# Ordering at the start of the ScalarE program in the expert selection stage, against the preceding attention layer's last output store

A Trainium2 kernel in raw Bass, reviewed for correctness before it was run.

## The reference

~~~python
import numpy as np
import jax
import jax.numpy as jnp
def _softmax(x, axis=-1):
    return jax.nn.softmax(x, axis=axis)
def _gelu(x):
    return jax.nn.gelu(x, approximate=True)
def _silu(x):
    return jax.nn.silu(x)
def _sigmoid(x):
    return jax.nn.sigmoid(x)
def _layernorm(x, axis=-1, eps=1e-05):
    m = jnp.mean(x, axis=axis, keepdims=True)
    v = jnp.var(x, axis=axis, keepdims=True)
    return (x - m) / jnp.sqrt(v + eps)
def _scatter_add(tgt, idx, src, axis=0):
    return tgt.at[idx].add(src)
def _segment_sum(src, seg, n):
    return jax.ops.segment_sum(src, seg, n)
kernel_name = 'mk_prb_d2_jaxref_r4_18b752'
def setup_inputs(seed: int=0):
    np.random.seed(seed)
    _w = jnp.asarray
    def _L0_attn_setup():
        import jax, jax.numpy as jnp
        import numpy as np
        DIM = 256
        N_HEADS = 16
        HEAD_DIM = DIM // N_HEADS
        D_LATENT = 64
        B, T = (1, 1024)
        key = jax.random.key(seed)
        ks = jax.random.split(key, 6)
        s = 0.02
        return {'x': jax.random.normal(ks[0], (B, T, DIM), dtype=jnp.float32), 'W_DKV': jax.random.normal(ks[1], (DIM, D_LATENT), dtype=jnp.float32) * s, 'W_UK': jax.random.normal(ks[2], (D_LATENT, DIM), dtype=jnp.float32) * s, 'W_UV': jax.random.normal(ks[3], (D_LATENT, DIM), dtype=jnp.float32) * s, 'W_UQ': jax.random.normal(ks[4], (DIM, DIM), dtype=jnp.float32) * s, 'W_O': jax.random.normal(ks[5], (DIM, DIM), dtype=jnp.float32) * s}
    _L0_attn_in = _L0_attn_setup()
    def _L0_ffn_setup():
        import jax, jax.numpy as jnp
        import numpy as np
        D_IN, D_HID = (256, 1024)
        def _ternary(key, shape):
            return jax.random.randint(key, shape, -1, 2).astype(jnp.float32)
        def _tlin(x, w, s):
            return jnp.einsum('bsi,oi->bso', x, w) * s
        key = jax.random.key(seed)
        ks = jax.random.split(key, 12)
        inv = lambda fan: 1.0 / np.sqrt(fan).astype(np.float32)
        return {'x': jax.random.normal(ks[0], (4, 512, D_IN), dtype=jnp.float32), 'w1_w': _ternary(ks[1], (D_HID, D_IN)), 'w1_s': jax.random.uniform(ks[2], (D_HID,), dtype=jnp.float32) * inv(D_IN), 'w2_w': _ternary(ks[3], (D_HID, D_IN)), 'w2_s': jax.random.uniform(ks[4], (D_HID,), dtype=jnp.float32) * inv(D_IN), 'h1_w': _ternary(ks[5], (D_HID, D_HID)), 'h1_s': jax.random.uniform(ks[6], (D_HID,), dtype=jnp.float32) * inv(D_HID), 'h2_w': _ternary(ks[7], (D_HID, D_HID)), 'h2_s': jax.random.uniform(ks[8], (D_HID,), dtype=jnp.float32) * inv(D_HID), 'w3_w': _ternary(ks[9], (D_IN, D_HID)), 'w3_s': jax.random.uniform(ks[10], (D_IN,), dtype=jnp.float32) * inv(D_HID)}
    _L0_ffn_in = _L0_ffn_setup()
    def _L1_attn_setup():
        import jax, jax.numpy as jnp
        import numpy as np
        DIM = 256
        HEADS = 16
        HEAD_DIM = DIM // HEADS
        NUM_FILTERS = 4
        NUM_TAPS = 101
        RES = 128
        def _fir_fft(c, sig):
            R = sig.shape[0]
            L = R + c.shape[0] - 1
            out = jnp.fft.ifft(jnp.fft.fft(sig, n=L) * jnp.fft.fft(c, n=L)).real
            return out[:R]
        key = jax.random.key(seed)
        ks = jax.random.split(key, 5)
        B, S = (2, 512)
        x = jax.random.normal(ks[0], (B, S, DIM), dtype=jnp.float32)
        Wqkv = jax.random.normal(ks[1], (3 * DIM, DIM), dtype=jnp.float32) * DIM ** (-0.5)
        Wout = jax.random.normal(ks[2], (DIM, DIM), dtype=jnp.float32) * DIM ** (-0.5)
        Wpos = jax.random.normal(ks[3], (HEADS, NUM_FILTERS), dtype=jnp.float32) * 0.5
        coeffs = jax.random.normal(ks[4], (NUM_FILTERS, NUM_TAPS), dtype=jnp.float32) * 0.05
        return {'x': x, 'Wqkv': Wqkv, 'Wout': Wout, 'Wpos': Wpos, 'coeffs': coeffs}
    _L1_attn_in = _L1_attn_setup()
    def _L1_ffn_setup():
        import jax, jax.numpy as jnp
        import numpy as np
        DM, NE, ES, ESZ = (256, 16, 4, 64)
        BATCH, SEQ = (8, 512)
        key = jax.random.key(seed)
        k = jax.random.split(key, 5)
        scale = 0.02
        return {'x': jax.random.normal(k[0], (BATCH, SEQ, DM), dtype=jnp.float32), 'controller': jax.random.normal(k[1], (DM, NE, ES), dtype=jnp.float32) * scale, 'f1': jax.random.normal(k[2], (DM, NE, ES, ESZ), dtype=jnp.float32) * scale, 'f2': jax.random.normal(k[3], (NE, ES, ESZ, DM), dtype=jnp.float32) * scale, 'bias': jax.random.normal(k[4], (NE, ES, ESZ), dtype=jnp.float32) * scale}
    _L1_ffn_in = _L1_ffn_setup()
    _d = {'L0_attn_x': _L0_attn_in['x'], 'L0_attn_W_DKV': _L0_attn_in['W_DKV'], 'L0_attn_W_UK': _L0_attn_in['W_UK'], 'L0_attn_W_UV': _L0_attn_in['W_UV'], 'L0_attn_W_UQ': _L0_attn_in['W_UQ'], 'L0_attn_W_O': _L0_attn_in['W_O'], 'L0_ffn_w1_w': _L0_ffn_in['w1_w'], 'L0_ffn_w1_s': _L0_ffn_in['w1_s'], 'L0_ffn_w2_w': _L0_ffn_in['w2_w'], 'L0_ffn_w2_s': _L0_ffn_in['w2_s'], 'L0_ffn_h1_w': _L0_ffn_in['h1_w'], 'L0_ffn_h1_s': _L0_ffn_in['h1_s'], 'L0_ffn_h2_w': _L0_ffn_in['h2_w'], 'L0_ffn_h2_s': _L0_ffn_in['h2_s'], 'L0_ffn_w3_w': _L0_ffn_in['w3_w'], 'L0_ffn_w3_s': _L0_ffn_in['w3_s'], 'L1_attn_Wqkv': _L1_attn_in['Wqkv'], 'L1_attn_Wout': _L1_attn_in['Wout'], 'L1_attn_Wpos': _L1_attn_in['Wpos'], 'L1_attn_coeffs': _L1_attn_in['coeffs'], 'L1_ffn_controller': _L1_ffn_in['controller'], 'L1_ffn_f1': _L1_ffn_in['f1'], 'L1_ffn_f2': _L1_ffn_in['f2'], 'L1_ffn_bias': _L1_ffn_in['bias']}
    _x0 = _d['L0_attn_x']
    _d['L0_attn_x'] = jax.random.normal(jax.random.fold_in(jax.random.key(seed), 1), (8, 512, 256), dtype=_x0.dtype)
    del _x0
    return _d
def reference(L0_attn_x, L0_attn_W_DKV, L0_attn_W_UK, L0_attn_W_UV, L0_attn_W_UQ, L0_attn_W_O, L0_ffn_w1_w, L0_ffn_w1_s, L0_ffn_w2_w, L0_ffn_w2_s, L0_ffn_h1_w, L0_ffn_h1_s, L0_ffn_h2_w, L0_ffn_h2_s, L0_ffn_w3_w, L0_ffn_w3_s, L1_attn_Wqkv, L1_attn_Wout, L1_attn_Wpos, L1_attn_coeffs, L1_ffn_controller, L1_ffn_f1, L1_ffn_f2, L1_ffn_bias):
    def _L0_attn_ref(x, W_DKV, W_UK, W_UV, W_UQ, W_O):
        import jax, jax.numpy as jnp
        import numpy as np
        DIM = 256
        N_HEADS = 16
        HEAD_DIM = DIM // N_HEADS
        D_LATENT = 64
        B, T = (1, 1024)
        b, t, d = x.shape
        h, hd = (N_HEADS, HEAD_DIM)
        c_kv = x @ W_DKV
        k = (c_kv @ W_UK).reshape(b, t, h, hd)
        v = (c_kv @ W_UV).reshape(b, t, h, hd)
        q = (x @ W_UQ).reshape(b, t, h, hd)
        scale = 1.0 / jnp.sqrt(jnp.asarray(hd, x.dtype))
        scores = jnp.einsum('bqhd,bkhd->bhqk', q, k) * scale
        causal = jnp.tril(jnp.ones((t, t), dtype=bool))
        scores = jnp.where(causal, scores, jnp.asarray(-jnp.inf, scores.dtype))
        probs = jax.nn.softmax(scores, axis=-1)
        ctx = jnp.einsum('bhqk,bkhd->bqhd', probs, v).reshape(b, t, d)
        return ctx @ W_O
    def _L0_ffn_ref(x, w1_w, w1_s, w2_w, w2_s, h1_w, h1_s, h2_w, h2_s, w3_w, w3_s):
        import jax, jax.numpy as jnp
        import numpy as np
        D_IN, D_HID = (256, 1024)
        def _ternary(key, shape):
            return jax.random.randint(key, shape, -1, 2).astype(jnp.float32)
        def _tlin(x, w, s):
            return jnp.einsum('bsi,oi->bso', x, w) * s
        h = jax.nn.silu(_tlin(x, w1_w, w1_s)) * _tlin(x, w2_w, w2_s)
        h = jax.nn.gelu(_tlin(h, h1_w, h1_s), approximate=False)
        h = jax.nn.gelu(_tlin(h, h2_w, h2_s), approximate=False)
        return _tlin(h, w3_w, w3_s)
    def _L1_attn_ref(x, Wqkv, Wout, Wpos, coeffs):
        import jax, jax.numpy as jnp
        import numpy as np
        DIM = 256
        HEADS = 16
        HEAD_DIM = DIM // HEADS
        NUM_FILTERS = 4
        NUM_TAPS = 101
        RES = 128
        def _fir_fft(c, sig):
            R = sig.shape[0]
            L = R + c.shape[0] - 1
            out = jnp.fft.ifft(jnp.fft.fft(sig, n=L) * jnp.fft.fft(c, n=L)).real
            return out[:R]
        B, S, D = x.shape
        scale = HEAD_DIM ** (-0.5)
        proto = jnp.linspace(0.0, 1.0, RES).astype(x.dtype)
        table = jax.vmap(_fir_fft, in_axes=(0, None))(coeffs, proto).T
        r = jnp.arange(S)
        rel = jnp.abs(r[None, :] - r[:, None]).astype(jnp.float32) / max(S - 1, 1)
        idx = jnp.clip(jnp.round(rel * (RES - 1)).astype(jnp.int32), 0, RES - 1)
        pos_feat = table[idx]
        pos_bias = jnp.einsum('ijf,hf->hij', pos_feat, Wpos)
        qkv = jnp.einsum('bsd,ed->bse', x, Wqkv)
        q, k, v = jnp.split(qkv, 3, axis=-1)
        q = q.reshape(B, S, HEADS, HEAD_DIM)
        k = k.reshape(B, S, HEADS, HEAD_DIM)
        v = v.reshape(B, S, HEADS, HEAD_DIM)
        logits = jnp.einsum('bihd,bjhd->bhij', q, k) * scale + pos_bias[None]
        attn = jax.nn.softmax(logits, axis=-1)
        out = jnp.einsum('bhij,bjhd->bihd', attn, v).reshape(B, S, D)
        return jnp.einsum('bsd,ed->bse', out, Wout)
    def _L1_ffn_ref(x, controller, f1, f2, bias):
        import jax, jax.numpy as jnp
        import numpy as np
        DM, NE, ES, ESZ = (256, 16, 4, 64)
        BATCH, SEQ = (8, 512)
        ne = controller.shape[1]
        d = x.shape[-1]
        grouped = x.reshape(x.shape[:-2] + (-1, ne, d))
        logits = jnp.einsum('...btd,des->...btes', grouped, controller)
        tie = jnp.linspace(0.0, 1e-06, ne, dtype=logits.dtype).reshape(ne, 1, 1)
        logits = logits + tie
        perm = (logits == jnp.max(logits, axis=-3, keepdims=True)).astype(x.dtype)
        sel = jnp.einsum('...btd,...btes->...besd', grouped, perm)
        inner = jax.nn.relu(jnp.einsum('...besd,desf->...besf', sel, f1) + bias)
        inter = jnp.einsum('...besf,esfd->...besd', inner, f2)
        out = jnp.einsum('...besd,...btes->...btd', inter, perm)
        return out.reshape(x.shape)
    x = L0_attn_x
    xn = _layernorm(x, axis=-1)
    x = x + _L0_attn_ref(xn, L0_attn_W_DKV, L0_attn_W_UK, L0_attn_W_UV, L0_attn_W_UQ, L0_attn_W_O) + _L0_ffn_ref(xn, L0_ffn_w1_w, L0_ffn_w1_s, L0_ffn_w2_w, L0_ffn_w2_s, L0_ffn_h1_w, L0_ffn_h1_s, L0_ffn_h2_w, L0_ffn_h2_s, L0_ffn_w3_w, L0_ffn_w3_s)
    xn = _layernorm(x, axis=-1)
    x = x + _L1_attn_ref(xn, L1_attn_Wqkv, L1_attn_Wout, L1_attn_Wpos, L1_attn_coeffs) + _L1_ffn_ref(xn, L1_ffn_controller, L1_ffn_f1, L1_ffn_f2, L1_ffn_bias)
    return x
_drawn_inputs = setup_inputs
def setup_inputs(seed=0):
    import zlib
    import numpy as np
    out = dict(_drawn_inputs(seed))
    spreads = {}
    factors = {}
    for name, (base, spread) in spreads.items():
        noise = np.random.default_rng([zlib.crc32(name.encode()), seed]).standard_normal(out[name].shape)
        drawn = base * np.exp(spread * noise) if base else spread * noise
        out[name] = jnp.asarray(drawn.astype(out[name].dtype))
    for name, factor in factors.items():
        out[name] = (out[name] * factor).astype(out[name].dtype)
    return out
~~~

## The kernel before

This version failed with a data race:

~~~text
RaceCondition: Single-core race (core 0)
WRITE(chosen) without proper synchronization with prior op READ(l1_out_sb) that updates l1_out_saved to 144, but this WRITE only waited on l1_out_saved >= 128 since its last clear or decrement (24 increments before that are not counted). The prior op is SDMA packets on HWDGE queue of Activation (qActDynamicHW) engines 0,1,2,3,4,5,6,7,8,9,10,11,12,13,14,15 (#15 on engine 0).
Prior Instruction I-9076 : ACT DMACopy wait:S[l1_out_ready]>=8 out=[dt.float32@attn1_set+917504:[[256, 128], [32768, 4], [1, 256]]] in=[dt.float32@l1_out_sb_set:[[1024, 128], [256, 4], [1, 256]]] queue=qActDynamicHW mode=Copy oob_is_err=True cce_op=AluOpType.bypass single_packet=False ant_dge_precooked=True  update:S[l1_out_saved]+=16
Current Instruction I-11464 : ACT Activation wait:S[s_sel_ps]>=2 out=[dt.float32@chosen_set+16384:[[32768, 128], [128, 128], [1, 4]]] in=[dt.float32@s_ps3_set:[[512, 128], [1, 64], [64, 2], [128, 4]], 0, 1, 0] func=ActivationFunctionType.Copy  update:S[s_copied]++1
~~~

Parts that the change does not touch are left out, as marked.

~~~python
from contextlib import ExitStack
import numpy as np
import concourse.bass as bass
from concourse import mybir
F32 = mybir.dt.float32
F32R = mybir.dt.float32r
BF16 = mybir.dt.bfloat16
ALU = mybir.AluOpType
ACT = mybir.ActivationFunctionType
AX_X = mybir.AxisListType.X
P = 128
B, T, D = 8, 512, 256
KD = D // P
TT = T // P
H, HD = 16, 16
PAIRS = H // 2
QUADS = H // 4
HROWS = P // 2
LATENT = 64
HID = 1024
KH = HID // P
NE, ES, ESZ = 16, 4, 64
E = NE * ES
GROUPS = B * T // NE
RES, TAPS = 128, 101
NEG = -1.0e30
MIN_N = 256
PARTS = ((0, 1), (1, 0), (0, 0))
EPS = 1.0e-5
UW = 2 * T - P
# ... lines 31 to 35 left out
def consts():
# ... lines 37 to 51 left out
    tie = np.tile(np.float32(1e-6) * step, (P, T // NE)).astype(np.float32)
# ... lines 53 to 68 left out
def latent_attention(nc, x_d, out_d, xh_d, xl_d, w, c, sems, front):
    with ExitStack() as ctx:
        def sb(name, shape, dt=F32):
            return ctx.enter_context(nc.sbuf_tensor(f"l0_{name}", shape, dt))
        tallies = []
        def sem(name, per=0, grant=0, unit=1):
            tallies.append(Tally(sems.enter_context(nc.semaphore(f"l0_{name}")), per, grant, unit))
            return tallies[-1]
        STEPS, LAG, RING = 32, 13, 4
# ... lines 78 to 102 left out
        slots = [ctx.enter_context(nc.psum_tensor(f"l0_slot{j}", [P, 2, T], F32)) for j in range(3)]
        m_bank, o_bank = (ctx.enter_context(nc.psum_tensor(f"l0_{n}", [P, T], F32)) for n in ("m_bank", "o_bank"))
# ... lines 105 to 129 left out
        STEADY = []
# ... lines 131 to 166 left out
        LAST_READ = {"score": a_max, "prob": p_exp, "x_turn": xt_full, "v": v_ready, "qk": qk_copied,
                     "heads_turn": mix_ready, "mix_turn": mt_full, "out": out_ready}
        READS = {"heads_turn": 2}
        USES = [e for e in STEADY if e[0] in LAST_READ]
# ... lines 171 to 574 left out
def biased_attention(nc, x_d, out_d, xh_d, xl_d, xn_d, w, c, sems, used, x_stored):
    with ExitStack() as ctx:
        def sb(name, shape, dt=F32):
            return ctx.enter_context(nc.sbuf_tensor(f"l1_{name}", shape, dt))
        tallies = []
        def sem(name, per=0, grant=0, unit=1):
            tallies.append(Tally(sems.enter_context(nc.semaphore(f"l1_{name}")), per, grant, unit))
            return tallies[-1]
        STEPS, LAG, RING, TAKEN = 32, 12, 4, 3
# ... lines 584 to 606 left out
        slots = [ctx.enter_context(nc.psum_tensor(f"l1_slot{j}", [P, 2, T], F32)) for j in range(3)]
        single, o_bank = (ctx.enter_context(nc.psum_tensor(f"l1_{n}", [P, T], F32)) for n in ("single", "o_bank"))
# ... lines 609 to 632 left out
    STEADY = []
# ... lines 634 to 661 left out
    LAST_READ = {"score": a_max, "prob": None, "v": v_ready, "out": out_ready,
                 "maxima": tops_ready, "x_turn": xl_ready, "qk": low_ready, "heads_turn": mix_ready, "mix_turn": ml_ready}
    PAIRED = [e for e in STEADY if e[0] in ("score", "prob", "v", "out")]
    SINGLE = [e for e in STEADY if e[0] in ("maxima", "x_turn", "qk", "heads_turn", "mix_turn")]
# ... lines 666 to 756 left out
    def open_weights(dve):
        for m, (name, dst) in enumerate((("q", wq), ("k", wk), ("v", wv), ("o", wo))):
            dve.wait_ge(w_high.sem, m + 1)
            dve.scalar_tensor_tensor(dst[:, 1], raw[name], HD ** -0.5 if name == "k" else 1.0,
                                     dst[:, 0].bitcast(F32), ALU.mult, ALU.subtract).then_inc(w_ready.sem, 1)
    opening_of = Opening()
    opening_of.sp, opening_of.pool, opening_of.act, opening_of.dve, opening_of.weights = \
        open_sp, open_pool, open_act, open_dve, open_weights
    next_opening = yield opening_of
    with nc.Block() as block:
        @block.sync
# ... lines 768 to 1078 left out
class Layers:
    NAMES = ("w1", "w2", "h1", "h2", "w3")
    def __init__(self, nc, ctx, tag, low_too):
        self.low_too, self.tallies = low_too, []
        def sem(name, per=0, grant=0, unit=1):
            self.tallies.append(Tally(ctx.enter_context(nc.semaphore(f"{tag}_{name}")), per, grant, unit))
# ... lines 1085 to 1252 left out
FULL_PASS = ExitStack()
class Front:
    CH, HALF = 1024, HID // 2
    WIDE = {"w1": HID, "w2": HID, "h1": HID, "h2": HID, "w3": D}
    DEEP = {"w1": KD, "w2": KD, "h1": KH, "h2": KH, "w3": KH}
    BLOCKS = [(m, half) for half in range(2) for m in ("w1", "w2")] + [(m, k) for m in ("h1", "h2") for k in range(KH)] + \
             [("w3", half) for half in range(2)]
    EARLY = 4
    def __init__(self, nc, ctx, sems, x_d, attn_d, xh_d, xl_d, out_d, w, c, lo_d, bias):
        def sb(name, shape, dt=F32):
            return ctx.enter_context(nc.sbuf_tensor(f"f_{name}", shape, dt))
# ... lines 1264 to 1307 left out
def layers(nc, x_d, attn_d, xh_d, xl_d, out_d, w, c, lo_d, bias, front, used):
    with ExitStack() as ctx:
        def sb(name, shape, dt=F32):
            return ctx.enter_context(nc.sbuf_tensor(f"f_{name}", shape, dt))
# ... lines 1312 to 1326 left out
        psum = [ctx.enter_context(nc.psum_tensor(f"f_ps{j}", [P, T], F32)) for j in range(8)]
# ... lines 1328 to 1330 left out
        PIECES = (("w1", 0), ("w2", 0), ("w3", 0), ("h1", 0), ("h1", 1), ("h2", 0), ("h2", 1))
# ... lines 1332 to 1360 left out
    STREAM = [(m, o) for o in range(KH) for m in ("w1", "w2")] + [("h1", o) for o in range(KH)] + \
# ... lines 1362 to 1509 left out
            dve.memset(worst[:], 0.0).then_inc(worst_done.sem, 1)
            dve.wait_ge(s_in.sem, 16 * 6)
            dve.tensor_scalar(t.gate_s[:], t.gate_s[:], 0.5, None, ALU.mult).then_inc(s_done.sem, 1)
            dve.wait_ge(s_done.sem, 1)
            dve.tensor_tensor(t.both_s[:], t.gate_s[:], t.both_s[:], ALU.mult).then_inc(s_done.sem, 1)
            dve.wait_ge(s_done.sem, 2)
            def compare(i, n):
                for u in ((0, 1), (2,), (3,), (4,), (5,), (6,), (), ())[n - 2 * KH]:
                    wide_ = piece_of(u, 0)[1]
                    dve.wait_ge(p_rounded.sem, p_rounded.at(u + 1, i))
                    dve.wait_ge(compared.sem, compared.at(2 * u, i))
                    if u == 0:
                        dve.wait_ge(worst_done.sem, worst_done.at(0, i))
                    pair = raw[:, u % 2, 0:wide_], rounded[:, 0:wide_].bitcast(F32)
                    for sign in range(2):
                        if sign:
                            dve.wait_ge(compared.sem, compared.at(2 * u + 1, i))
                        dve.sem_inc(held.sem, 1)
                        dve.tensor_tensor_reduce(junk[:, 0:wide_], pair[sign], pair[1 - sign], 1.0, 0.0,
                                                 ALU.subtract, ALU.max, peaks[:, sign, u:u + 1]).then_inc(compared.sem, 1)
                if n == 3 * KH - 2:
                    dve.wait_ge(compared.sem, compared.at(2 * len(PIECES), i))
                    dve.wait_ge(worst_done.sem, worst_done.at(0, i))
                    dve.tensor_tensor(worst[:], worst[:], peaks[:], ALU.max).then_inc(worst_done.sem, 1)
            def flag_beside(n):
                if KH <= n < 2 * KH:
                    compare(B - 1, n + KH)
                if n == 2 * KH - 1:
                    dve.wait_ge(worst_done.sem, worst_done.at(1, B - 1))
                    dve.tensor_reduce(worst_of[:], worst[:].rearrange("p a n -> p (a n)"), AX_X, ALU.max)\
                       .then_inc(found.sem, 1)
                if n == 2 * KH + 3:
                    dve.wait_ge(worst_ps.sem, 1)
                    dve.tensor_reduce(top_of[:], psum[0][0:1, 0:P], AX_X, ALU.max).then_inc(found.sem, 1)
                    dve.wait_ge(found.sem, 2)
                    dve.tensor_scalar(flag[:], top_of[:], 0.0, None, ALU.is_gt).then_inc(found.sem, 1)
            def rows_ahead():
                if_not_exact(dve, again_dve)
                opening.dve(dve)
            with dve.Fori(0, B - 1) as i:
                f.dve_batch(dve, i, t, lambda n: compare(i, n) if n >= 2 * KH else None)
            f.dve_batch(dve, B - 1, t, flag_beside, rows_ahead)
            opening.weights(dve)
        @block.tensor
        def _(pe):
            f.pe_batch(pe, 0, t, parts_there)
            with pe.Fori(1, B - 1) as i:
                f.pe_batch(pe, i, t, all_there)
            def table_beside(o):
                if o == 3:
                    table.first_product(pe)
                if o == 5:
                    table.products(pe)
                if o == KH - 1:
                    pe.wait_ge(table.ext_ready, 2)
                if o == 2 * KH + 2:
                    pe.wait_ge(found.sem, 1)
                    pe.transpose(psum[0][0:1, 0:P], worst_of[:], ident[:]).then_inc(worst_ps.sem, 1)
            f.pe_batch(pe, B - 1, t, all_there, table_beside)
            if_not_exact(pe, again_pe)
    yield
def skewed(eng, front, back):
    front(0, 0)
    for s in range(2):
        front(s + 1, (s + 1) % 2)
        back(s, s)
    with eng.Fori(1, B // 2 - 1) as i:
        for s in range(2):
            front(i * 2 + (s + 1), (s + 1) % 2)
            back(i * 2 + s, s)
    front(B - 1, 1)
    back(B - 2, 0)
    back(B - 1, 1)
def two_ahead(eng, ahead, middle, back):
    def next_of(b, s):
        return lambda: middle(b, s)
    def second_of(b, s):
        return lambda: ahead(b, s)
    def nothing():
        pass
    ahead(0, 0)
    middle(0, 0)
    ahead(1, 1)
    for s in range(2):
        back(s, s, next_of(s + 1, (s + 1) % 2), second_of(s + 2, s))
    with eng.Fori(1, B // 2 - 1) as i:
        for s in range(2):
            back(i * 2 + s, s, next_of(i * 2 + (s + 1), (s + 1) % 2), second_of(i * 2 + (s + 2), s))
    back(B - 2, 0, next_of(B - 1, 1), nothing)
    back(B - 1, 1, nothing, nothing)
def choose(nc, sel, xh_d, xl_d, xn_d, pt_d, controller, c, first):
    with ExitStack() as ctx:
        def sb(name, shape, dt=F32):
            return ctx.enter_context(nc.sbuf_tensor(f"s_{name}", shape, dt))
        tallies = []
        def sem(name, per=0, grant=0, unit=1):
            tallies.append(Tally(ctx.enter_context(nc.semaphore(f"s_{name}")), per, grant, unit))
            return tallies[-1]
        G = P // NE
        ident, group, w_raw = sb("ident", [P, P]), sb("group", [P, G]), sb("w_raw", [P, KD, E])
        w_low, w_high = sb("w_low", [P, KD, P], F32R), sb("w_high", [P, KD, P], F32R)
        tie, parity = sb("tie", [P, T]), sb("parity", [P, T])
        xh, xl, xn = [], [], []
        for s in range(2):
            xh.append(sb(f"xh{s}", [P, KD, T], F32R))
            xl.append(sb(f"xl{s}", [P, KD, T], F32R))
            xn.append(sb(f"xn{s}", [P, TT, D]))
        th, tl = sb("th", [P, 2, TT, D], F32R), sb("tl", [P, 2, TT, D], F32R)
        logits, best = sb("logits", [P, T]), sb("best", [P, T // NE])
        perm, picks = sb("perm", [P, 2, T]), sb("picks", [P, 2, T])
        blocks = sb("blocks", [P, 2, TT, G, E], F32R)
        banks = [ctx.enter_context(nc.psum_tensor(f"s_ps{j}", [P, T], F32)) for j in range(8)]
        lg_bank, tr_bank, sel_banks = banks[0], banks[1], banks[2:6]
        consts_in, w_in, w_hi, w_ready = sem("consts_in", unit=16), sem("w_in", unit=16), sem("w_hi"), sem("w_ready")
        xt_in = [sem(f"xt_in{s}", 2, unit=16) for s in range(2)]
        xn_in = [sem(f"xn_in{s}", 1, unit=16) for s in range(2)]
        pt_saved = [sem(f"pt_saved{s}", 1, unit=16) for s in range(2)]
        th_ready, tl_ready = sem("th_ready", 1), sem("tl_ready", 1)
        lg_ps, lg_ready, best_ready = sem("lg_ps", 1), sem("lg_ready", 1), sem("best_ready", 1)
        perm_ready, pt_ready = sem("perm_ready", 1), sem("pt_ready", 1)
        tr_ps, blocks_ready = sem("tr_ps", 1), sem("blocks_ready", TT)
        sel_ps = sem("sel_ps", 2 * TT)
        copied = sem("copied", 2 * TT)
        def wait(eng, tally, k, b):
            value = tally.at(k, b)
            if not isinstance(value, int) or value > 0:
                eng.wait_ge(tally.sem, value)
        def slot_wait(eng, tally, k, b, s):
            if isinstance(b, int):
                if tally.at(k, b // 2) > 0:
                    eng.wait_ge(tally.sem, tally.at(k, b // 2))
            else:
                eng.wait_ge(tally.sem, b * (tally.per // 2) + (tally.at(k) - s * (tally.per // 2)))
        def chosen(n, b):
            halves = sel[:, n % 2].rearrange("p e (a g) -> p e a g", a=2)
            return halves[:, :, :, bass.ds(b * (TT * G // 2) + n // 2 * (G // 2), G // 2)]
        def picked(n):
            return sel_banks[n % 4][:].rearrange("p (g a e) -> p e a g", a=2, e=E)
        def load_rows(sp, b, s):
            sp.dma_start(xh[s][:].bitcast(F32), xh_d[b]).then_inc(xt_in[s].sem, 16)
            sp.dma_start(xl[s][:].bitcast(F32), xl_d[b]).then_inc(xt_in[s].sem, 16)
        def open_sp(sp):
            sp.dma_start(w_raw[:], controller.rearrange("(k p) n -> p k n", p=P)).then_inc(w_in.sem, 16)
            load_rows(sp, 0, 0)
            sp.dma_start(xn[0][:], xn_d[0]).then_inc(xn_in[0].sem, 16)
            for dst, src in ((tie, "c_tie"), (group, "c_group"), (ident, "c_ident"), (parity, "c_parity")):
                sp.dma_start(dst[:], c[src]).then_inc(consts_in.sem, 16)
        def open_dve(dve):
            dve.wait_ge(w_in.sem, 16)
            twice = [w[:].rearrange("p k (e a) -> p (k e) a", a=2) for w in (w_high, w_low)]
            once = w_raw[:].rearrange("p k e -> p (k e)").unsqueeze(2).to_broadcast([P, KD * E, 2])
            dve.tensor_copy(twice[0], once).then_inc(w_hi.sem, 1)
            dve.wait_ge(w_hi.sem, 1)
            dve.tensor_tensor(twice[1], once, twice[0].bitcast(F32), ALU.subtract).then_inc(w_ready.sem, 1)
        def done(tallies, last_saved):
            opening_of.used, opening_of.last_saved = tallies, last_saved
        opening_of = Opening()
        opening_of.sp, opening_of.dve, opening_of.done = open_sp, open_dve, done
        yield opening_of
        with nc.Block() as block:
            @block.sync
            def _(sp):
                def ahead(b, s):
                    if isinstance(b, int) and b == 0:
                        return
                    wait(sp, lg_ps, -1, b)
                    load_rows(sp, b, s)
                def rows(b, s):
                    if isinstance(b, int) and b == 1:
                        first.load(sp)
                    if isinstance(b, int) and b == 0:
                        return
                    wait(sp, tl_ready, -1, b)
                    sp.dma_start(xn[s][:], xn_d[b]).then_inc(xn_in[s].sem, 16)
                def back(b, s, next_rows, second):
                    next_rows()
                    second()
                two_ahead(sp, ahead, rows, back)
                sp.wait_ge(opening_of.last_saved.sem, opening_of.last_saved.at(1, B - 1))
                clears(sp, opening_of.used)
            @block.gpsimd
            def _(pool):
                def front(b, s):
                    slot_wait(pool, xn_in[s], 1, b, s)
                    wait(pool, th_ready, 1, b)
                    wait(pool, sel_ps, 2 * TT, b - 2)
                    pool.tensor_tensor(tl[:, s], xn[s][:], th[:, s].bitcast(F32), ALU.subtract).then_inc(tl_ready.sem, 1)
                def back(b, s):
                    wait(pool, perm_ready, 1, b)
                    if not isinstance(b, int) or b >= 2:
                        slot_wait(pool, pt_saved[s], 0, b, s)
                    pool.tensor_tensor(picks[:, s], perm[:, s], parity[:], ALU.mult).then_inc(pt_ready.sem, 1)
                    wait(pool, pt_ready, 1, b)
                    pool.dma_start(pt_d[b], picks[:, s]).then_inc(pt_saved[s].sem, 16)
                pool.wait_ge(consts_in.sem, 16 * 4)
                skewed(pool, front, back)
                for s in range(2):
                    pool.wait_ge(pt_saved[s].sem, pt_saved[s].at(1, B // 2 - 1))
            @block.scalar
            def _(act):
                def front(b, s):
                    slot_wait(act, xn_in[s], 1, b, s)
                    wait(act, sel_ps, 2 * TT, b - 2)
                    act.activation(th[:, s], xn[s][:], ACT.Copy).then_inc(th_ready.sem, 1)
                def back(b, s):
                    for n in range(2 * TT):
                        wait(act, sel_ps, n + 1, b)
                        act.activation(chosen(n, b), picked(n), ACT.Copy).then_inc(copied.sem, 1)
                skewed(act, front, back)
            @block.vector
            def _(dve):
                dve.wait_ge(consts_in.sem, 16 * 4)
                def ahead(b, s):
                    wait(dve, best_ready, 0, b)
                    wait(dve, perm_ready, 0, b)
                    wait(dve, lg_ps, 1, b)
                    dve.tensor_tensor(logits[:], lg_bank[:], tie[:], ALU.add).then_inc(lg_ready.sem, 1)
                    wait(dve, lg_ready, 1, b)
                    grouped = logits[:].rearrange("p (g j) -> p g j", j=NE)
                    dve.tensor_reduce(best[:], grouped, AX_X, ALU.max).then_inc(best_ready.sem, 1)
                    wait(dve, best_ready, 1, b)
                    wait(dve, tr_ps, 1, b - 2)
                    wait(dve, pt_ready, 1, b - 2)
                    dve.tensor_tensor(perm[:, s].rearrange("p (g j) -> p g j", j=NE), grouped,
                                      best[:].unsqueeze(2).to_broadcast([P, T // NE, NE]), ALU.is_equal)\
                       .then_inc(perm_ready.sem, 1)
                def middle(b, s):
                    wait(dve, tr_ps, 1, b)
                    wait(dve, sel_ps, 2 * TT, b - 2)
                    for t in range(TT):
                        columns = tr_bank[:, t * P:(t + 1) * P:2].unsqueeze(1).to_broadcast([P, G, E])
                        dve.tensor_tensor(blocks[:, s, t], columns, group[:].unsqueeze(2).to_broadcast([P, G, E]), ALU.mult)\
                           .then_inc(blocks_ready.sem, 1)
                def back(b, s, next_blocks, second):
                    next_blocks()
                    second()
                two_ahead(dve, ahead, middle, back)
                first.spread(dve)
            @block.tensor
            def _(pe):
                pe.wait_ge(w_ready.sem, 1)
                def ahead(b, s):
                    slot_wait(pe, xt_in[s], 2, b, s)
                    wait(pe, lg_ready, 0, b)
                    pairs = [(w, x[:, k]) for k in range(KD) for w, x in
                             ((w_high[:, k], xl[s]), (w_low[:, k], xh[s]), (w_high[:, k], xh[s]))]
                    for m, (left, right) in enumerate(pairs):
                        ins = pe.matmul(lg_bank[:], left, right, start=m == 0, stop=m == len(pairs) - 1)
                    ins.then_inc(lg_ps.sem, 1)
                def middle(b, s):
                    wait(pe, perm_ready, 1, b)
                    wait(pe, blocks_ready, 0, b)
                    for t in range(TT):
                        ins = pe.transpose(tr_bank[:, t * P:(t + 1) * P], perm[:, s, t * P:(t + 1) * P], ident[:])
                    ins.then_inc(tr_ps.sem, 1)
                def back(b, s, next_turns, second):
                    wait(pe, tl_ready, 1, b)
                    for n in range(2 * TT):
                        t, half = n // 2, n % 2
                        wait(pe, copied, n - 3, b)
                        wait(pe, blocks_ready, t + 1, b)
                        cut = slice(half * P, (half + 1) * P)
                        rhs = blocks[:, s, t].rearrange("p g e -> p (g e)")
                        out = sel_banks[n % 4][:]
                        pe.matmul(out, tl[:, s, t, cut], rhs, start=True, stop=False)
                        pe.matmul(out, th[:, s, t, cut], rhs, start=False, stop=True).then_inc(sel_ps.sem, 1)
                        if n == 3:
                            next_turns()
                            second()
                two_ahead(pe, ahead, middle, back)
    yield
class Turns:
    R, TURNS = 2, E // 4
    def __init__(self, nc, ctx, f1, f2, bias):
        def sb(name, shape):
            return ctx.enter_context(nc.sbuf_tensor(f"e_{name}", shape, F32))
        def sem(name, per=0, unit=1):
            return Tally(ctx.enter_context(nc.semaphore(f"e_{name}")), per, 0, unit)
        self.f1, self.f2, self.bias = f1, f2, bias
        self.bias_raw, self.bias_sb = sb("bias_raw", [P, E]), sb("bias", [P, E // 2])
        self.w1, self.w2 = [sb("w1_0", [P, KD, self.R * P])], [sb("w2_0", [P, self.R, D])]
        self.bias_in, self.bias_ready = sem("bias_in", unit=16), sem("bias_ready")
        self.w1_in, self.w2_in = ([sem(f"{n}_in{s}", 1, unit=16) for s in range(2)] for n in ("w1", "w2"))
    def more(self, nc, ctx):
        for n, tiles, shape in (("w1", self.w1, [P, KD, self.R * P]), ("w2", self.w2, [P, self.R, D])):
            tiles.append(ctx.enter_context(nc.sbuf_tensor(f"e_{n}_1", shape, F32)))
    def load_w1(self, sp, m):
        n = self.R * P
        sp.dma_start(self.w1[m % 2][:], self.f1[:, m * n:(m + 1) * n].rearrange("(k p) n -> p k n", p=P))\
          .then_inc(self.w1_in[m % 2].sem, 16)
    def load_w2(self, sp, m):
        n = self.R * P
        sp.dma_start(self.w2[m % 2][:], self.f2[m * n:(m + 1) * n].rearrange("(j p) d -> p j d", p=P))\
          .then_inc(self.w2_in[m % 2].sem, 16)
    def load(self, sp):
        for a in range(2):
            sp.dma_start(self.bias_raw[a * ESZ:(a + 1) * ESZ, :], self.bias).then_inc(self.bias_in.sem, 16)
        self.load_w1(sp, 0)
        self.load_w2(sp, 0)
    def spread(self, dve):
        dve.wait_ge(self.bias_in.sem, 32)
        for a in range(2):
            rows = slice(a * ESZ, (a + 1) * ESZ)
            dve.tensor_copy(self.bias_sb[rows], self.bias_raw[rows].rearrange("p (m a) -> p m a", a=2)[:, :, a])\
               .then_inc(self.bias_ready.sem, 1)
def apply(nc, sel, first, pt_d, x_d, attn_d, out_d, c):
    with ExitStack() as ctx:
        def sb(name, shape, dt=F32):
            return ctx.enter_context(nc.sbuf_tensor(f"e_{name}", shape, dt))
        def sem(name, per=0, unit=1):
            return Tally(ctx.enter_context(nc.semaphore(f"e_{name}")), per, 0, unit)
        first.more(nc, ctx)
        R, TURNS, C = first.R, first.TURNS, 4
        UNITS, TILES = R * TURNS, B * TT
        w1, w2 = first.w1, first.w2
        inner, ident = sb("inner", [P, 2, GROUPS]), sb("ident", [P, P])
        rows, picks = sb("rows", [P, 2, C, D]), sb("picks", [P, 2, T])
        x_in, attn, out_sb = sb("x_in", [P, 2, TT, D]), sb("attn", [P, 2, TT, D]), sb("out_sb", [P, 2, TT, D])
        banks = [ctx.enter_context(nc.psum_tensor(f"e_ps{j}", [P, T], F32)) for j in range(8)]
        in_banks, out_banks = banks[0:2], (banks[4:6], banks[6:8])
        turn_banks, sum_banks = out_banks, banks[2:4]
        ident_in, in_ps, inner_ready, out_ps = sem("ident_in", unit=16), sem("in_ps"), sem("inner_ready"), sem("out_ps")
        placed = [sem("placed0"), sem("placed1")]
        picks_in = [sem(f"picks_in{s}", 1, unit=16) for s in range(2)]
        sums_in = [sem(f"sums_in{s}", 2, unit=16) for s in range(2)]
        saved = [sem(f"saved{s}", 1, unit=16) for s in range(2)]
        added, turned, rows_ready = sem("added"), [sem("turned0"), sem("turned1")], [sem("rows0"), sem("rows1")]
        sum_ps, summed = sem("sum_ps"), sem("summed")
        def wait(eng, tally, n):
            if n > 0:
                eng.wait_ge(tally.sem, n)
        def late(hidden, output):
            for v in range(UNITS):
                hidden(v)
                if v:
                    output(v - 1)
            output(UNITS - 1)
        def place(a, v):
            return sel[:, :, 2 * v + a, :]
        def out_bank(a, v):
            return out_banks[a][v % 2][:].rearrange("p (k g) -> p k g", k=KD)
        def turned_rows(half, u):
            return turn_banks[half][u % 2][:].rearrange("p (q d) -> p q d", q=C // 2)
        with nc.Block() as block:
            @block.sync
            def _(sp):
                def load_sums(b):
                    s = b % 2
                    sp.dma_start(picks[:, s], pt_d[b]).then_inc(picks_in[s].sem, 16)
                    for dst, src in ((x_in, x_d), (attn, attn_d)):
                        sp.dma_start(dst[:, s], src[b].rearrange("(t p) d -> p t d", p=P)).then_inc(sums_in[s].sem, 16)
                sp.dma_start(ident[:], c["c_ident"]).then_inc(ident_in.sem, 16)
                for m in range(1, TURNS):
                    wait(sp, in_ps, R * (m - 1))
                    first.load_w1(sp, m)
                    wait(sp, out_ps, R * (m - 1))
                    first.load_w2(sp, m)
                for b in range(2):
                    load_sums(b)
                for b in range(B):
                    wait(sp, summed, TT * (b + 1))
                    sp.dma_start(out_d[b].rearrange("(t p) d -> p t d", p=P), out_sb[:, b % 2]).then_inc(saved[b % 2].sem, 16)
                    if b + 2 < B:
                        load_sums(b + 2)
                for s in range(2):
                    sp.wait_ge(saved[s].sem, 16 * (B // 2))
            @block.gpsimd
            def _(pool):
                for b in range(B):
                    wait(pool, sums_in[b % 2], 32 * (b // 2 + 1))
                    pool.tensor_tensor(x_in[:, b % 2], x_in[:, b % 2], attn[:, b % 2], ALU.add).then_inc(added.sem, 1)
            @block.scalar
            def _(act):
                def hidden(v):
                    wait(act, in_ps, v + 1)
                    wait(act, out_ps, v - 1)
                    act.activation(inner[:, v % 2], in_banks[v % 2][:, 0:GROUPS], ACT.Relu,
                                   bias=first.bias_sb[:, v:v + 1]).then_inc(inner_ready.sem, 1)
                def output(v):
                    wait(act, out_ps, v + 1)
                    act.activation(place(0, v), out_bank(0, v), ACT.Copy).then_inc(placed[0].sem, 1)
                act.wait_ge(first.bias_ready.sem, 2)
                late(hidden, output)
                for u in range(TILES):
                    wait(act, turned[0], u + 1)
                    wait(act, sum_ps, u - 1)
                    act.activation(rows[:, u % 2, 0:C // 2], turned_rows(0, u), ACT.Copy).then_inc(rows_ready[0].sem, 1)
            @block.vector
            def _(dve):
                for v in range(UNITS):
                    wait(dve, out_ps, v + 1)
                    dve.tensor_copy(place(1, v), out_bank(1, v)).then_inc(placed[1].sem, 1)
                def fetch(u):
                    wait(dve, turned[1], u + 1)
                    wait(dve, sum_ps, u - 1)
                    dve.tensor_copy(rows[:, u % 2, C // 2:C], turned_rows(1, u)).then_inc(rows_ready[1].sem, 1)
                def add(u):
                    b, t = u // TT, u % TT
                    if t == 0:
                        wait(dve, saved[b % 2], 16 * (b // 2))
                        wait(dve, added, b + 1)
# ... lines 1911 to 1977 left out
LATER = []
# ... lines 1979 to 1986 left out
def combine(nc, inter_d, pt_d, x_d, attn_d, out_d):
# ... lines 1988 to 1999 left out
    with ExitStack() as ctx:
        sel = ctx.enter_context(nc.sbuf_tensor("chosen", [P, KD, E, GROUPS], F32))
# ... lines 2002 to 2007 left out
_INS = ["L0_attn_x", "L0_attn_W_DKV", "L0_attn_W_UK", "L0_attn_W_UV", "L0_attn_W_UQ", "L0_attn_W_O",
# ... lines 2009 to 2011 left out
_TRANSPOSED = {"L0_ffn_w1_w", "L0_ffn_w2_w", "L0_ffn_h1_w", "L0_ffn_h2_w", "L0_ffn_w3_w", "L1_attn_Wqkv",
               "L1_attn_Wout", "L1_attn_Wpos", "L1_ffn_bias"}
_FLAT = {"L1_ffn_controller": (D, E), "L1_ffn_f1": (D, E * ESZ), "L1_ffn_f2": (E * ESZ, D), "L1_ffn_bias": (E, ESZ)}
_BY_TILE = {"L0_ffn_w1_s", "L0_ffn_w2_s", "L0_ffn_h1_s", "L0_ffn_h2_s"}
def program(nc, a, out, c):
    def scratch(name, shape, dt=F32):
        return nc.dram_tensor(name, shape, dt, kind=SCRATCH).ap()
# ... lines 2019 to 2040 left out
    with nc.sbuf_tensor("sel", [P, KD, E, GROUPS], F32) as sel:
# ... lines 2042 to 2044 left out
SCRATCH = "Internal"
def kernel(**inputs):
# ... lines 2047 to 2058 left out
    for name, x in arrays.items():
        ap = nc.dram_tensor(name, x.shape, mybir.dt.from_np(x.dtype), kind="ExternalInput").ap()
        (cs if name.startswith("c_") else aps)[name.removeprefix("in_")] = ap
    out = nc.dram_tensor("out", (B, T, D), F32, kind="ExternalOutput").ap()
# ... lines 2063 to 2066 left out
~~~

## The change

The selection stage reuses SBUF that belonged to the second attention layer, whose last output store may still be reading its staging tile when the stage starts. ScalarE now waits, at the head of its program in `choose`, until `last_saved` shows that the eighth batch has been stored. Only then does it round rows into `th` and copy selected rows into the large `sel` tensor. The wait uses the tally and value that the sync engine already uses before it clears the attention layer's semaphores.

~~~diff
--- before.py
+++ after.py
@@ -1706,8 +1706,9 @@
                 for s in range(2):
                     pool.wait_ge(pt_saved[s].sem, pt_saved[s].at(1, B // 2 - 1))
             @block.scalar
             def _(act):
+                act.wait_ge(opening_of.last_saved.sem, opening_of.last_saved.at(1, B - 1))
                 def front(b, s):
                     slot_wait(act, xn_in[s], 1, b, s)
                     wait(act, sel_ps, 2 * TT, b - 2)
                     act.activation(th[:, s], xn[s][:], ACT.Copy).then_inc(th_ready.sem, 1)
~~~

## The check

The check is the build for the chip, then a run in the instruction-level simulator with its race detector on. The run must end, and the outputs must be finite and agree with the reference within bounds. The ways it can end:

A. it passes
B. a data race: two accesses to the same memory (SBUF, PSUM or DRAM) that nothing orders, a PSUM bank conflict among them
C. a semaphore race: a wait that different increments can meet, or an increment or clear that is not ordered with a wait and can change what the wait sees
D. deadlock or hang: instructions wait on each other for ever, whether the build finds the cycle, the simulator stops, or the run times out
E. NaN or inf turns up in an output or on the way
F. wrong values: finite, but they differ from the reference by more than the check allows
G. a read of memory that was never written or still holds another tile's data, or an access out of bounds
H. the build refuses the kernel: no space, an operand or instruction that the hardware rules do not allow, or a check of the builder such as low-precision accumulation
I. the chip stops the program with an error

## The review, before the run

**The reported race.** The reader is the batch 7 store: its DRAM offset 917504 is 7 × 131072. It reads `l1_out_sb` and brings `l1_out_saved` to 144. The writer is `act.activation(chosen(n, b), picked(n), ACT.Copy)` at n = 1, b = 0. Its offset 16384 equals E × GROUPS, so it lands in `sel[:, 1]`. ScalarE had only observed 128.

**Wait value.** A value of 128 before batch 7 and 144 after it fits a tally with unit 16, one store per batch and one unit granted at the start: 16 × (1 + 7) = 128 and 16 × (1 + 7 + 1) = 144. `last_saved.at(1, B - 1)` is then 144, exactly what the store produces. Nothing increments beyond 144. The store of batch 7 follows the observed 128, so its 16 engine increments cannot be confused with those of an earlier store. This rests on `done(tallies, last_saved)` receiving the attention layer's output tally. That call is not shown, but the name and the sync engine's existing wait agree with it.

**Coverage.** During `choose` every write to `sel` is made by ScalarE in `back`, after the new wait in program order. While `sel` is live, no other tensor of the stage owns those bytes. PE and VectorE touch `sel` only in `apply`.

**Deadlock.** The store was issued earlier from ScalarE's own queue and needs only `l1_out_ready >= 8`, which the attention layer supplies. Nothing in `choose` feeds it. Pool and PE's matmuls in `back` merely start later, through `th_ready` and `tl_ready`.

**Clear against the new wait.** This place deserves the least trust. The sync engine runs `clears(sp, opening_of.used)`, which probably zeroes this same semaphore. A clear before ScalarE's wait would hang ScalarE.
- Before the clear, the sync engine passes `wait(sp, tl_ready, -1, b)` with b = 7, which is 6.
- Pool raises `tl_ready` only after `wait(pool, th_ready, 1, b)`.
- ScalarE raises `th_ready` only after the new wait.

The clear is therefore ordered behind the wait by a chain of semaphores.

**Build-time availability.** The sync function reads `opening_of.last_saved` in the same block before the scalar function is traced. The attribute exists.

**Counts in the stage, unchanged:**
- `sel_ps` and `copied` each rise by 8 per batch. PE waits `copied` at n − 3 before reusing `sel_banks[n % 4]`, so the copy of n − 4 is complete.
- `th[:, s]` is rewritten after `sel_ps` reaches 8 for b − 2, when all matmuls of that batch are done.
- `tl[:, s]` has the same guard on Pool.
- `blocks[:, s]` is rewritten after all matmuls of b − 2.
- `perm[:, s]` waits for both `tr_ps` and `pt_ready` of b − 2.
- `picks[:, s]` waits for `pt_saved[s]`.
- `lg_bank` is rewritten after `lg_ready` of the previous batch. `tr_bank` is rewritten after all four `blocks_ready` of the previous batch.
- `xh`/`xl` reloads wait for `lg_ps` of b − 1, which implies completion of b − 2. `xn` reloads wait for `tl_ready` of b − 1. Pool reads `xn` after ScalarE's `th_ready`, so both readers have finished.

**PSUM.** Each of the eight banks is one 2 KiB bank. Both accumulation chains open with `start=True`, and only one chain is open in a bank at a time. The Trainium skill's page on PSUM requires the first matmul of a group to reset the accumulate bits, and this code does so.

**DRAM.** `apply` reads `attn_d` from the sync queue after that engine's own 144 wait. `pt_d` is complete because Pool waits for both `pt_saved` tallies.

**Numerics and space.** No value, shape or allocation changes.

**What stays open.** The earlier run stopped at the first selected batch, so the later batches and all of `apply` were not reached. Another overlap with the attention layer could surface there, or a load of `xn_d` for a late batch that is not ordered with its store. Nothing in the visible code shows such a gap.

A 0.73, B 0.12, C 0.04, D 0.03, E 0.01, F 0.04, G 0.01, H 0.01, I 0.01

Forecast: A

## The result

The version passed the check. It also gave the right result on a Trainium2 chip.

## Why

**What decides it.** The two versions differ by one line. The run before it stopped on the write to `chosen` against the read of `l1_out_sb`. With `act.wait_ge(opening_of.last_saved.sem, opening_of.last_saved.at(1, B - 1))` at the head of the ScalarE program, the check passes.

**The pair that raced.** The earlier instruction is the attention layer's store at `attn1_set+917504`. That is 7 × 131072, where 131072 = T × D, so it is batch 7. It reads `l1_out_sb` and raises `l1_out_saved` to 144. The later one is the copy in `back` that waits for `s_sel_ps` to reach 2, which is n = 1 of batch 0. Its offset 16384 is E × GROUPS = 64 × 256, the second half of the large tensor. ScalarE had only waited for 128, one store short. Both instructions sit in ScalarE's stream, but the DMA engines read the tile after the issue, so program order does not protect it.

In the old `choose`, the wait for the last store stood on the sync engine, after `two_ahead(sp, ahead, rows, back)`. It ordered the clear and what follows. It did not order ScalarE's first copies.

**The value.** One batch's store is worth 16, and 144 − 128 = 16. `at(1, B - 1)` names batch 7. A slip to `B - 2` would give 128 if the tally steps by 16 per batch, and 128 is the value the report calls insufficient.

**The position.** Every write to the large tensor in `choose` is `act.activation(chosen(n, b), picked(n), ACT.Copy)` in `back`, after the wait in program order. The same wait placed after `skewed(act, front, back)` would come after all those writes and leave the race.

**No deadlock.** In ScalarE's stream the store I-9076 stands before the copy I-11464. The store's own wait, `l1_out_ready` at 8, is therefore met and the store issued before ScalarE goes on to the new wait. The new wait then needs only that transfer to finish, and nothing in `choose` feeds it.

**The clear.** The sync engine ends with `clears(sp, opening_of.used)`. If that clears this semaphore before ScalarE has passed its wait, ScalarE hangs. For batch 7 sync passes `wait(sp, tl_ready, -1, b)`. Pool raises `tl_ready` only after `wait(pool, th_ready, 1, b)`, and ScalarE raises `th_ready` only after the new wait. The clear therefore comes later. Without an ordering of this kind the new line could have brought a semaphore race or a hang (not run).

**The rest of the stage.** The earlier run stopped at the first selected batch. The passing run covers the later batches and `apply`, so no second unordered overlap was found there.

**What is not settled.** The bodies of `Tally`, `clears` and the call to `done` are left out. That `last_saved` is the tally behind `l1_out_saved` follows from the cure, not from a line. The report calls the tensor `chosen`, the name that `combine` gives it, while `program` has one of the same shape named `sel`; the lines that would show how the two relate are left out. Whether a wait just before the first write at n = 1 would suffice was not run.

## On a chip

The version also gave the right result on a Trainium2 chip, but right values from one run do not show ordering, since a store can happen to finish in time. The Trainium skill's page on DMA says that only the full increment of a transfer means its data has landed, and that transfers sharing one semaphore can fill each other's counts. A wait for the total of all the stores, as the numbers in the report imply here, leaves no such gap.

## The review in hindsight

The forecast was right. The step that decided it was the reading of the value: "16 × (1 + 7) = 128 and 16 × (1 + 7 + 1) = 144", which ties the new wait to the store in the report, together with the point that every write to the large tensor follows the wait. The chain from `tl_ready` through `th_ready` closed a hazard the new line could add, the clear.

One wording is loose. The review says "`xn` reloads wait for `tl_ready` of b − 1", and likewise that the `xh`/`xl` reloads wait for `lg_ps` of b − 1. Elsewhere `wait(pool, th_ready, 1, b)` means that batch b is done, so a k of −1 gives the value b − 1, which means that batches up to b − 2 are done. The review's own figure of 6 for b = 7 says the same. Read as a count, b − 1 is right; read as a batch, as "of b − 2" is meant in the bullet on `perm`, it states a margin one batch too large. The conclusion stands either way, because the slot's previous user is b − 2.

## What to carry to other kernels

When a stage takes over memory from an earlier one, check that each engine that writes the memory first has itself waited, directly or through a chain, for the last DMA that reads the old contents. A wait on another engine at the end of the stage does not order the first writes, and the writing engine having issued that DMA itself does not order its compute writes either. When a wait is added on a semaphore that is later cleared, find the chain that puts the clear after the new wait. Compare the value with the full count after the last transfer, since one transfer short was the race here.
